# A change to a kernel

A Trainium2 kernel in raw Bass. Each change is traced through the code before it is run; then its result is given, and at the end why.

## The inputs

From the reference program:

~~~python
kernel_name = 'mk_cond_seq_d2_seqx_r4_4ecc62'
~~~

The reference program's inputs, by name, type and shape:

~~~text
x: float32 [16, 256, 256]
cond_1024: float32 [16, 256]
mask_BxS_bf1: bool [16, 256]
L0_cond_w_proj: float32 [512, 256]
L0_cond_b_proj: float32 [512]
L0_cond_rms_weight: float32 [256]
L1_cond_wq: float32 [256, 256]
L1_cond_bq: float32 [256]
L1_cond_wk: float32 [256, 256]
L1_cond_bk: float32 [256]
L1_cond_wv: float32 [256, 256]
L1_cond_bv: float32 [256]
L1_cond_wo: float32 [256, 256]
L1_cond_bo: float32 [256]
L1_cond_ln1_g: float32 [256]
L1_cond_ln1_b: float32 [256]
L1_cond_ada1_w: float32 [256, 512]
L1_cond_ada1_b: float32 [512]
L1_cond_ln2_g: float32 [256]
L1_cond_ln2_b: float32 [256]
L1_cond_ada2_w: float32 [256, 512]
L1_cond_ada2_b: float32 [512]
L1_cond_ff_w1: float32 [256, 1024]
L1_cond_ff_b1: float32 [1024]
L1_cond_ff_w2: float32 [1024, 256]
L1_cond_ff_b2: float32 [256]
~~~

## The kernel

This version passes the check below. Parts that the changes do not touch are left out, as marked.

~~~python
from contextlib import ExitStack
import numpy as np
import concourse.bass as bass
from concourse import mybir
F32 = mybir.dt.float32
F32R = mybir.dt.float32r
U8 = mybir.dt.uint8
ACT = mybir.ActivationFunctionType
ALU = mybir.AluOpType
AX = mybir.AxisListType
P = 128
NB, SEQ, D = 16, 256, 256
NH, HD = 16, 16
FF = 1024
NT = SEQ // P
KD = D // P
MF = FF // P
PAIRS = NH // 2
QUADS = NH // 4
STK = 64
VW = 32
EPS_RMS, EPS_LN, EPS_Q = 1e-6, 1e-5, 1e-5
ROUND = 1.5 * 2.0 ** 23
MASKED = 1e30
V_G, V_B, V_ADA, V_BV, V_F1, V_SPLIT, V_SEL = 0, 4, 8, 16, 18, 26, 27
V_ONE = V_SEL + NB
V_N = V_ONE + 1
R_QK, R_O, R_F, R_N = 0, 2 * D, 3 * D, 4 * D
SETUP_COND = 10
SETUP_WSUM = SETUP_COND + 1
SETUP_WQ = SETUP_WSUM + 2 * KD + 7
SETUP_EMB = SETUP_WQ + 4
SETUP_AFF = SETUP_EMB + 4
SETUP_ALL = SETUP_AFF + 5
PE_CT, PE_SUM, PE_EMB, PE_ADA = 1, 2, 3, 4
def build(nc, x_in, cond, cond_t, mask, wproj_t, rows48, vecs, bias_row, rope, ident_in,
          wqkv_in, wo_in, ada1_in, ada2_in, w1_in, w2_in, out):
    with ExitStack() as ctx:
        def sb(name, shape, dt=F32):
            return ctx.enter_context(nc.sbuf_tensor(name, shape, dt))
        def pb(name, shape):
            return ctx.enter_context(nc.psum_tensor(name, shape, F32))
        def sem(name):
            return ctx.enter_context(nc.semaphore(name))
        X = sb("X", [P, NB * NT, D])
        wqkv = sb("wqkv", [P, 2, KD, 3 * D], F32R)
        wo = sb("wo", [P, 2, KD, D], F32R)
        w2 = sb("w2", [P, 2, MF, D], F32R)
        w1_raw = sb("w1_raw", [P, KD, FF])
        vec = sb("vec", [P, V_N])
        rope_sb = sb("rope_sb", [P, 2, NT, HD])
        ident = sb("ident", [P, P])
        ones_r = sb("ones_r", [P, P], F32R)
        all_ones = sb("all_ones", [P, P])
        brow_r = sb("brow_r", [P, R_N], F32R)
        mask_u8 = sb("mask_u8", [P, NB, NT], U8)
        mask_f = sb("mask_f", [P, NB, NT])
        mask_b = sb("mask_b", [P, NB, NT])
        c_st = sb("c_st", [NB, 4])
        condT = sb("condT", [P, KD, NB])
        cqT = sb("cqT", [P, KD, 48])
        w_st = sb("w_st", [P, 4])
        r16 = sb("r16", [48, 3 * D])
        emb_r = sb("emb_r", [48, 2 * D], F32R)
        sel_b = sb("sel_b", [48, P], F32R)
# ... lines 66 to 71 left out
        bn = sb("bn", [P, NT, 6])
        mv = sb("mv", [P, NT, 2])
# ... lines 74 to 95 left out
        onT = sb("onT", [P, 2, KD, SEQ], F32R)
# ... lines 97 to 105 left out
        wo_raw = rot_flat[:, KD * 3 * D:KD * 4 * D].rearrange("p (k n) -> p k n", k=KD)
        w2_raw = oT[:].rearrange("p u g n -> p (u g n)").rearrange("p (m n) -> p m n", m=MF)
        w1 = tok[:].rearrange("p t a h s -> p (t a h s)").rearrange("p (a k n) -> p a k n", a=2, k=KD)
        g_f = [src.rearrange("p (u m n) -> p u m n", u=2, m=2)[:, u] for src in (
            qk[:].rearrange("p t n -> p (t n)"), rot_flat[:, 2 * NT * D:4 * NT * D]) for u in range(2)]
        g_h, g_l = qst, kst
        yout = rot_flat[:, 0:2 * NT * D].rearrange("p (u t n) -> p u t n", u=2, t=NT)
        s1 = pb("s1", [P, 2, NT, SEQ])
        s2 = pb("s2", [P, 2, NT, SEQ])
        po = pb("po", [P, 2 * SEQ])
        mb = [pb(f"mb{i}", [P, 512]) for i in range(3)]
        ld = {k: sem("ld_" + k) for k in ("wp", "c16", "ident", "ada", "small", "wqkv", "w2", "w1")}
        x_loaded = [sem("x_loaded0"), sem("x_loaded1")]
        zeroed = sem("zeroed")
        dve_setup = sem("dve_setup")
        act_setup = sem("act_setup")
        pool_setup = sem("pool_setup")
        pe_setup = sem("pe_setup")
        squared, rin_s, rin_ready, scaled, x1_ready = (sem(n) for n in ("squared", "rin_s", "rin_ready", "scaled", "x1_ready"))
        bn_s, mv_ready, rstd_s, rstd_ready, xh_ready = (sem(n) for n in ("bn_s", "mv_ready", "rstd_s", "rstd_ready", "xh_ready"))
        sel_ready, ab_done = sem("sel_ready"), sem("ab_done")
        xt_done, h_f, h_hi, hT_ready = (sem(n) for n in ("xt_done", "h_f", "h_hi", "hT_ready"))
        qk_done, rotated, summed, hi_ready, tok_ready = (sem(n) for n in ("qk_done", "rotated", "summed", "hi_ready", "tok_ready"))
        tq_done = [sem("tq_done0"), sem("tq_done1")]
        stk_ready = [sem("stk_ready0"), sem("stk_ready1")]
        s1_done, maxed, mt_done, mrow_ready = (sem(n) for n in ("s1_done", "maxed", "mt_done", "mrow_ready"))
        max_in = [sem("max_in0"), sem("max_in1")]
        s2_done, exped, pv_done, ot_ready = (sem(n) for n in ("s2_done", "exped", "pv_done", "ot_ready"))
        v_done, v_ready, vmask_ready = sem("v_done"), sem("v_ready"), sem("vmask_ready")
        bt_done, rec_ready, on_ready, ont_done, on_f, on_hi, ont_ready = (
            sem(n) for n in ("bt_done", "rec_ready", "on_ready", "ont_done", "on_f", "on_hi", "ont_ready"))
        wo_done, x2_ready = sem("wo_done"), sem("x2_ready")
        bn2_s, mv2_ready, rstd2_s, rstd2_ready, xh2_ready = (sem(n) for n in ("bn2_s", "mv2_ready", "rstd2_s", "rstd2_ready", "xh2_ready"))
        xt2_done, h2_f, h2_hi, h2T_ready, f1_done = (sem(n) for n in ("xt2_done", "h2_f", "h2_hi", "h2T_ready", "f1_done"))
        gelued, g_hi, g_ready, f2_done, y_ready = (sem(n) for n in ("gelued", "g_hi", "g_ready", "f2_done", "y_ready"))
        stored = [sem("stored0"), sem("stored1")]
        def ff_bank(m):
            return (s1, s2)[m // 4][:, m // 2 % 2, m % 2, :]
        def wait(eng, s, value):
            if not isinstance(value, int) or value > 0:
                eng.wait_ge(s, value)
        def pipeline(eng, iteration):
            for b in range(-3, 2):
                iteration(b, b % 2, b // 2)
            with eng.Fori(0, (NB - 5) // 2) as i:
                for u in range(2):
                    iteration(i * 2 + (2 + u), u, i + 1)
            for b in range(2 + (NB - 5) // 2 * 2, NB):
                iteration(b, b % 2, b // 2)
        def live(b):
            return not isinstance(b, int) or 0 <= b < NB
        def first(b):
            return isinstance(b, int) and b == -3
        def last(b):
            return isinstance(b, int) and b == NB - 1
        def feed_forward(eng, iteration):
            for n in range(1, 4):
                iteration(n, n % 2, n // 2)
            with eng.Fori(0, (NB - 5) // 2) as i:
                for u in range(2):
                    iteration(i * 2 + (4 + u), u, i + 2)
            for n in range(4 + (NB - 5) // 2 * 2, NB + 1):
                iteration(n, n % 2, n // 2)
        block = ctx.enter_context(nc.Block())
        def by(s, per, n):
            return lambda batch: (s, batch * per + n)
        USES = [(0, 1, by(stk_ready[1], 4, 1)), (1, 1, by(stk_ready[1], 4, 2)),
# ... lines 173 to 184 left out
        def bank(k):
            return mb[USES[k][0]]
# ... lines 187 to 197 left out
        def _(sp):
            sp.dma_start(c16, cond).then_inc(ld["c16"], 16)
            sp.dma_start(wp, wproj_t.rearrange("(k p) n -> p k n", p=P)).then_inc(ld["wp"], 16)
            sp.dma_start(ident[:], ident_in).then_inc(ld["ident"], 16)
            sp.dma_start(condT[:], cond_t.rearrange("(k p) n -> p k n", p=P)).then_inc(ld["ada"], 16)
            for n, a in enumerate((ada1_in, ada2_in)):
                sp.dma_start(ada_sb[n], a.rearrange("(k p) n -> p k n", p=P)).then_inc(ld["ada"], 16)
            sp.dma_start(r16[:], rows48).then_inc(ld["small"], 16)
            sp.dma_start(vec[:], vecs).then_inc(ld["small"], 16)
            sp.dma_start(rope_sb[:], rope).then_inc(ld["small"], 16)
            sp.dma_start(mask_u8[:], mask).then_inc(ld["small"], 16)
            sp.wait_ge(zeroed, 1)
            sp.dma_start(brow[0:1, :], bias_row).then_inc(ld["small"], 16)
            sp.dma_start(brow[32:33, :], bias_row).then_inc(ld["small"], 16)
            def load_x(b, par):
                sp.dma_start(X[:, bass.ds(b * NT, NT), :],
                             x_in[bass.ds(b * SEQ, SEQ), :].rearrange("(t p) n -> p t n", p=P)).then_inc(x_loaded[par], 16)
            load_x(0, 0)
            sp.dma_start(wqkv_raw, wqkv_in.rearrange("(k p) n -> p k n", p=P)).then_inc(ld["wqkv"], 16)
            load_x(1, 1)
            sp.dma_start(wo_raw, wo_in.rearrange("(k p) n -> p k n", p=P)).then_inc(ld["wqkv"], 16)
            sp.dma_start(w2_raw, w2_in.rearrange("(m p) n -> p m n", p=P)).then_inc(ld["w2"], 16)
            for b in (2, 3):
                sp.wait_ge(x_loaded[b % 2], 16)
                load_x(b, b % 2)
            sp.dma_start(w1_raw[:], w1_in.rearrange("(k p) n -> p k n", p=P)).then_inc(ld["w1"], 16)
            def maxima_to_stacks(par, u):
                for j in range(2):
                    sp.dma_start(qst[STK * j:STK * j + 1, par, 4 * u:4 * u + 4, :].bitcast(F32),
                                 mrow[32 * u + 4 * j:32 * u + 4 * j + 4, :].bitcast(F32)).then_inc(max_in[u], 16)
            def iteration(b, par, hb):
                if live(b):
                    wait(sp, mrow_ready, 2 * b + 2)
                    maxima_to_stacks(par, 1)
                if live(b) and live(b + 4):
                    wait(sp, x_loaded[par], (hb + 2) * 16)
                    load_x(b + 4, par)
                if live(b + 1):
                    wait(sp, mrow_ready, 2 * b + 3)
                    maxima_to_stacks(1 - par, 0)
            pipeline(sp, iteration)
            def store(n, par, hn):
                if live(n - 1):
                    wait(sp, y_ready, n)
                    sp.dma_start(out[bass.ds((n - 1) * SEQ, SEQ), :].rearrange("(t p) n -> p t n", p=P),
                                 yout[:, 1 - par]).then_inc(stored[1 - par], 16)
            feed_forward(sp, store)
            for s in stored:
                sp.wait_ge(s, 16 * NB // 2)
        @block.gpsimd
        def _(pool):
# ... lines 249 to 257 left out
            g.memset(val[:], 0.0).then_inc(zeroed, 1)
            pool.wait_ge(zeroed, 9)
            g.memset(tok[:, :, 0, :, 1:2].bitcast(F32), 1.0).then_inc(zeroed, 1)
            g.memset(tok[:, :, 1, :, 0:1].bitcast(F32), 1.0).then_inc(zeroed, 1)
            pool.wait_ge(zeroed, 11)
            def on_lower(n):
                if live(n):
                    wait(pool, on_hi, n + 1)
                    g.tensor_tensor(onT[:, 1], onf[:], onT[:, 0].bitcast(F32), ALU.subtract).then_inc(ont_ready, 1)
            def iteration(b, par, hb):
                f, s, l = b + 2, b + 1, b + 3
                def inverse_rms():
                    if live(l):
                        wait(pool, squared, l + 1)
                        g.tensor_tensor(ss2[:], ss[:], eps_rms[:], ALU.add).then_inc(rin_s, 1)
                        wait(pool, rin_s, l + 1)
                        wait(pool, scaled, l)
                        g.tensor_tensor(rin[:], ss2[:], neg_half[:, 0:NT], ALU.pow).then_inc(rin_ready, 1)
                if live(l):
                    wait(pool, ab_done, l)
                    g.tensor_copy(sel_b[:], vec[0:48, bass.ds(l + V_SEL, 1)].to_broadcast([48, P])).then_inc(sel_ready, 1)
                if isinstance(b, int) and b < 0:
                    inverse_rms()
                if live(f):
                    wait(pool, h_hi, f + 1)
                    g.tensor_tensor(hT[:, par, 1], hf[:], hT[:, par, 0].bitcast(F32), ALU.subtract).then_inc(hT_ready, 1)
                if not isinstance(b, int) or b >= 0:
                    inverse_rms()
                def add(t):
                    if live(f):
                        wait(pool, rotated, 2 * f + t + 1)
                        wait(pool, hi_ready, 2 * (f - 1) + t + 1)
                        g.tensor_tensor(qk[:, t, :], rot[:, t, 0, :], rot[:, t, 1, :], ALU.add).then_inc(summed, 1)
                if live(s):
                    wait(pool, pv_done, 4 * b)
                    for t in range(NT):
                        m = g.tensor_copy(val[:, 1 - par, t, :, HD:HD + 1],
                                          mask_f[:, bass.ds(s, 1), t:t + 1].to_broadcast([P, NH, 1]))
                    m.then_inc(vmask_ready, 1)
                if first(b):
                    for n, (w, raw) in enumerate(((wqkv[:], wqkv_raw), (wo[:], wo_raw), (w2[:], w2_raw))):
                        pool.wait_ge(act_setup, n + 1)
                        g.tensor_tensor(w[:, 1], raw, w[:, 0].bitcast(F32), ALU.subtract).then_inc(pool_setup, 1)
                def lower(t):
                    if live(f):
                        wait(pool, hi_ready, 2 * f + t + 1)
                        slots = tok[:, t].rearrange("p a h (s e) -> p a h s e", e=HD)
                        src = qk[:, t, :].rearrange("p (a h e) -> p a h e", a=2, e=HD)
                        g.tensor_tensor(slots[:, 0, :, 3, :], src[:, 0], slots[:, 0, :, 1, :].bitcast(F32), ALU.subtract)
                        g.tensor_tensor(slots[:, 1, :, 2, :], src[:, 1], slots[:, 1, :, 1, :].bitcast(F32), ALU.subtract)
                        g.tensor_copy(slots[:, 1, :, 0, 1:2],
                                      mask_b[:, bass.ds(f, 1), t:t + 1].to_broadcast([P, NH, 1])).then_inc(tok_ready, 1)
                add(0)
                lower(0)
                add(1)
                if live(l):
                    wait(pool, mv_ready, l + 1)
                    g.tensor_tensor(var2[:], mv[:, :, 1], eps_ln[:], ALU.add).then_inc(rstd_s, 1)
                    wait(pool, rstd_s, l + 1)
                    wait(pool, xh_ready, l)
                    g.tensor_tensor(rstd[:], var2[:], neg_half[:], ALU.pow).then_inc(rstd_ready, 1)
                lower(1)
                if last(b):
                    rstd2(0)
                    pool.wait_ge(act_setup, 4)
                    g.tensor_tensor(w1[:, 1], w1_raw[:], w1[:, 0].bitcast(F32), ALU.subtract).then_inc(pool_setup, 1)
                    h2_lower(0, 0)
                on_lower(b - 1)
            pool.wait_ge(ld["small"], 16 * 6)
            def rstd2(n):
                if live(n):
                    wait(pool, mv2_ready, n + 1)
                    g.tensor_tensor(var2[:], mv[:, :, 1], eps_ln[:], ALU.add).then_inc(rstd2_s, 1)
                    wait(pool, rstd2_s, n + 1)
                    wait(pool, xh2_ready, n)
                    g.tensor_tensor(rstd[:], var2[:], neg_half[:], ALU.pow).then_inc(rstd2_ready, 1)
            def h2_lower(n, par):
                if live(n):
                    wait(pool, h2_hi, n + 1)
                    g.tensor_tensor(hT[:, par, 1], hf[:], hT[:, par, 0].bitcast(F32), ALU.subtract).then_inc(h2T_ready, 1)
            def g_lower(n, par, i):
                if live(n):
                    wait(pool, g_hi, 4 * n + i + 1)
                    m = slice(2 * i, 2 * i + 2)
                    g.tensor_tensor(g_l[:, par, m, :], g_f[i], g_h[:, par, m, :].bitcast(F32), ALU.subtract).then_inc(g_ready, 1)
            def ff_iteration(n, par, hn):
                rstd2(n + 1)
                g_lower(n, par, 0)
                g_lower(n, par, 1)
                h2_lower(n + 1, 1 - par)
                g_lower(n, par, 2)
                g_lower(n, par, 3)
            pipeline(pool, iteration)
            rstd2(1)
            g_lower(0, 0, 0)
            h2_lower(1, 1)
            g_lower(0, 0, 1)
            on_lower(NB - 1)
            g_lower(0, 0, 2)
            g_lower(0, 0, 3)
            feed_forward(pool, ff_iteration)
        @block.scalar
        def _(act):
            def exp(b, p):
                if live(b):
                    wait(act, s2_done, 8 * b + p + 1)
                    if p % 2 == 0:
                        wait(act, pv_done, 4 * b + p // 2 - 1)
                    nc.scalar.activation(prob[:, (p // 2) % 2, 2 * (p % 2):2 * (p % 2) + 2].rearrange("p j t n -> p (j t n)"),
                                         s2[:].rearrange("p j t n -> p (j t n)"), ACT.Exp,
                                         scale=1.0 / float(np.sqrt(HD))).then_inc(exped, 1)
            def mix_out(b, par, g):
                if live(b):
                    wait(act, pv_done, 4 * b + g + 1)
                    wait(act, bt_done, 2 * (b - 1))
                    nc.scalar.copy(oT[:, par, g, :], po[:, 0:SEQ]).then_inc(ot_ready, 1)
            def stack(n, par, u, w):
                if live(n):
                    t, keys = w // 2, w % 2
                    src = bank((U_STK0, U_STK1)[u][w])[:].rearrange("p (i n) -> p i n", i=4)
                    wait(act, tq_done[u], 4 * n + w + 1)
                    wait(act, s2_done, 8 * (n - 2) + 4 * (u + 1))
                    nc.scalar.copy((qst, kst)[keys][:, par, 4 * u:4 * u + 4, t * P:(t + 1) * P], src).then_inc(stk_ready[u], 1)
            def hi(f, t):
                if live(f):
                    wait(act, summed, 2 * f + t + 1)
                    wait(act, tq_done[1], 4 * (f - 1) + 2 * t + 2)
                    slots = tok[:, t].rearrange("p a h (s e) -> p a h s e", e=HD)
                    src = qk[:, t, :].rearrange("p (a h o e) -> p a h o e", a=2, o=1, e=HD)
                    nc.scalar.copy(slots[:, 0, :, 1:3, :], src[:, 0].to_broadcast([P, NH, 2, HD]))
                    nc.scalar.copy(slots[:, 1, :, 1:4:2, :],
                                   src[:, 1].to_broadcast([P, NH, 2, HD])).then_inc(hi_ready, 1)
            def mix_affine(n):
                if live(n):
                    wait(act, ont_done, n + 1)
                    wait(act, ont_ready, n)
                    for k in range(KD):
                        a = nc.scalar.activation(onf[:, k, :], bank(U_ONT)[:, k * SEQ:(k + 1) * SEQ], ACT.Identity,
                                                 bias=vec[:, V_BV + k:V_BV + k + 1])
                    a.then_inc(on_f, 1)
            def affine2(n, src):
                if live(n):
                    wait(act, xt2_done, n + 1)
                    wait(act, h2T_ready, n)
                    for k in range(KD):
                        a = nc.scalar.activation(hf[:, k, :], src[:, k * SEQ:(k + 1) * SEQ], ACT.Identity,
                                                 bias=aff[:, 1, KD + k, bass.ds(n, 1)], scale=aff[:, 0, KD + k, bass.ds(n, 1)])
                    a.then_inc(h2_f, 1)
# ... lines 406 to 413 left out
            def ff_iteration(n, par, hn):
                gelu(n, 0)
                gelu(n, 1)
                affine2(n + 1, mb[1])
                gelu(n, 2)
                gelu(n, 3)
            def iteration(b, par, hb):
                f, s, l = b + 2, b + 1, b + 3
                if isinstance(b, int) and b == 0:
                    act.wait_ge(pool_setup, 3)
                exp(b, 0)
                mix_out(b - 1, 1 - par, 3)
                stack(s, 1 - par, 1, 0)
                stack(s, 1 - par, 1, 1)
                exp(b, 1)
                stack(s, 1 - par, 1, 2)
                stack(s, 1 - par, 1, 3)
                if live(l):
                    wait(act, x_loaded[1 - par], (hb + 2 + par) * 16)
                    wait(act, rin_ready, l)
                    for t in range(NT):
                        q = nc.scalar.activation(sq_junk[:, t, :], X[:, bass.ds(l * NT + t, 1), :].rearrange("p o n -> p (o n)"),
                                                 ACT.Square, scale=1.0 / float(np.sqrt(D)), accum_out=ss[:, t:t + 1])
                    q.then_inc(squared, 1)
                if first(b):
                    act.wait_ge(ld["wqkv"], 32)
                    nc.scalar.copy(wqkv[:, 0], wqkv_raw).then_inc(act_setup, 1)
                    nc.scalar.copy(wo[:, 0], wo_raw).then_inc(act_setup, 1)
                    act.wait_ge(ld["w2"], 16)
                    nc.scalar.copy(w2[:, 0], w2_raw).then_inc(act_setup, 1)
                    act.wait_ge(dve_setup, SETUP_AFF)
                exp(b, 2)
                if last(b):
                    affine2(0, x2_bank0)
                exp(b, 3)
                mix_out(b, par, 0)
                hi(f, 0)
                exp(b, 4)
                exp(b, 5)
                hi(f, 1)
                mix_affine(b - 1)
                mix_out(b, par, 1)
                stack(f, par, 0, 0)
                stack(f, par, 0, 1)
                exp(b, 6)
                stack(f, par, 0, 2)
                stack(f, par, 0, 3)
                exp(b, 7)
                mix_out(b, par, 2)
                if last(b + 1):
                    act.wait_ge(ld["w1"], 16)
                    act.wait_ge(tq_done[1], 4 * NB)
                    nc.scalar.copy(w1[:, 0], w1_raw[:]).then_inc(act_setup, 1)
                if last(b):
                    act.wait_ge(summed, 2 * NB)
                    act.wait_ge(tok_ready, 2 * NB)
                if live(l):
                    wait(act, xt_done, l + 1)
                    wait(act, hT_ready, l)
                    for k in range(KD):
                        a = nc.scalar.activation(hf[:, k, :], bank(U_XT)[:, k * SEQ:(k + 1) * SEQ], ACT.Identity,
                                                 bias=aff[:, 1, k, bass.ds(l, 1)], scale=aff[:, 0, k, bass.ds(l, 1)])
                    a.then_inc(h_f, 1)
# ... lines 477 to 486 left out
        def _(dve):
            v = nc.vector
            count = [0]
            def step(ins):
                count[0] += 1
                ins.then_inc(dve_setup, 1)
                dve.wait_ge(dve_setup, count[0])
# ... lines 494 to 507 left out
            assert count[0] == SETUP_WSUM
            dve.wait_ge(pe_setup, PE_CT)
            dve.wait_ge(zeroed, 3)
            for k in range(KD):
                for o in (0, 32):
                    step(v.tensor_copy(cqT[:, k, o:o + NB], mb[0][:, k * NB:(k + 1) * NB]))
            dve.wait_ge(pe_setup, PE_SUM)
            step(v.tensor_scalar(w_st[:, 1:2], mb[1][:, 0:1], 1.0 / (2 * D * D), EPS_Q, ALU.mult, ALU.max))
            step(v.reciprocal(w_st[:, 2:3], w_st[:, 1:2]))
# ... lines 517 to 522 left out
            dve.wait_ge(ld["small"], 16 * 6)
            dve.wait_ge(pe_setup, PE_EMB)
            step(v.tensor_tensor(emb, mb[2][0:48, :], r16[:, 0:2 * D], ALU.add))
            step(v.scalar_tensor_tensor(out=emb[:, 0:D], in0=emb[:, 0:D], scalar=1.0, in1=r16[:, 2 * D:3 * D],
# ... lines 527 to 530 left out
            assert count[0] == SETUP_EMB
            dve.wait_ge(pe_setup, PE_ADA)
            def column(c, n):
                return vec[:, c:c + n].rearrange("p (m o) -> p m o", o=1).to_broadcast([P, n, NB])
# ... lines 535 to 540 left out
            def setup_rest():
# ... lines 542 to 549 left out
                dve.wait_ge(pool_setup, 3)
            def maxima(s, p):
                if live(s):
                    u, i = p // 4, p % 4
                    wait(dve, s1_done, 8 * s + p + 1)
                    if i == 0:
                        wait(dve, mt_done, 2 * (s - 1) + u + 1)
                    dst = nmax[:, u].rearrange("p t (j i) -> p j t i", i=4)
                    v.tensor_reduce(dst[:, 8 * u:8 * u + 2, :, i:i + 1], s1[:], AX.X, ALU.max, negate=True).then_inc(maxed, 1)
            def maxima_row(n, u):
                if live(n):
                    wait(dve, mt_done, 2 * n + u + 1)
                    wait(dve, max_in[u], 32 * n)
                    v.tensor_copy(mrow[32 * u:32 * u + 8, :], bank((U_MT0, U_MT1)[u])[32 * u:32 * u + 8, 0:SEQ]).then_inc(mrow_ready, 1)
            def rotate(f, t):
                if live(f):
                    src = bank(U_QK[t])[:].rearrange("p (h e) -> p h e", e=HD)
                    swap = bank(U_QK[t])[:].rearrange("p (h i two) -> p h i two", i=HD // 2, two=2)[:, :, :, ::-1]
                    wait(dve, qk_done, 2 * f + t + 1)
                    wait(dve, summed, 2 * (f - 1) + t + 1)
                    v.tensor_tensor(rot[:, t, 0, :].rearrange("p (h e) -> p h e", e=HD), src,
                                    rope_sb[:, 0, t:t + 1, :].to_broadcast([P, 2 * NH, HD]), ALU.mult)
                    v.tensor_tensor(rot[:, t, 1, :].rearrange("p (h i two) -> p h i two", i=HD // 2, two=2), swap,
                                    rope_sb[:, 1, t:t + 1, :].rearrange("p o (i two) -> p o i two", two=2)
                                    .to_broadcast([P, 2 * NH, HD // 2, 2]), ALU.mult).then_inc(rotated, 1)
            def normalise(n, t):
                if live(n):
                    src = bank(U_BT[t])[:].rearrange("p (h e) -> p h e", e=VW)
                    wait(dve, bt_done, 2 * n + t + 1)
                    v.reciprocal(rec[:, t, :], src[:, :, HD]).then_inc(rec_ready, 1)
                    wait(dve, rec_ready, 2 * n + t + 1)
                    wait(dve, ont_done, n)
                    v.tensor_tensor(on[:, t, :].rearrange("p (h e) -> p h e", e=HD), src[:, :, 0:HD],
                                    rec[:, t, :].rearrange("p (h o) -> p h o", o=1).to_broadcast([P, NH, HD]),
                                    ALU.mult).then_inc(on_ready, 1)
            def on_upper(n):
                if live(n):
                    wait(dve, on_f, n + 1)
                    wait(dve, wo_done, n)
                    v.tensor_copy(onT[:, 0], onf[:]).then_inc(on_hi, 1)
            def residual(n):
                if live(n):
                    wait(dve, wo_done, n + 1)
                    x2 = X[:, bass.ds(n * NT, NT), :]
                    v.tensor_tensor(x2, bank(U_WO)[:].rearrange("p (t n) -> p t n", t=NT), x2, ALU.add).then_inc(x2_ready, 1)
            def iteration(b, par, hb):
                f, s, l = b + 2, b + 1, b + 3
                if live(f):
                    wait(dve, h_f, f + 1)
                    wait(dve, v_done, f - 1)
                    v.tensor_copy(hT[:, par, 0], hf[:]).then_inc(h_hi, 1)
                maxima(s, 0)
                if last(b):
                    norm2(0)
                residual(b - 2)
                maxima(s, 1)
                maxima_row(b, 1)
                maxima(s, 2)
                ab = bank(U_AB)[:].rearrange("p (ab o n) -> p ab o n", ab=2, o=1)
                if live(l):
                    wait(dve, rin_ready, l + 1)
                    wait(dve, ab_done, l + 1)
                    for t in range(NT):
                        x1 = X[:, bass.ds(l * NT + t, 1), :]
                        a = v.scalar_tensor_tensor(out=x1, in0=x1, scalar=rin[:, t:t + 1], in1=ab[:, 0],
                                                   op0=ALU.mult, op1=ALU.mult)
                    a.then_inc(scaled, 1)
                    wait(dve, scaled, l + 1)
                    x1 = X[:, bass.ds(l * NT, NT), :]
                    v.tensor_tensor(x1, x1, ab[:, 1].to_broadcast([P, NT, D]), ALU.add).then_inc(x1_ready, 1)
                rotate(f, 0)
                if live(l):
                    wait(dve, x1_ready, l + 1)
                    v.tensor_copy(wait_pad[:], ident[:, 0:1])
                    for t in range(NT):
                        a = v.bn_stats(bn[:, t, :], X[:, bass.ds(l * NT + t, 1), :].rearrange("p o n -> p (o n)"))
                    a.then_inc(bn_s, 1)
                    wait(dve, bn_s, l + 1)
                    v.tensor_copy(wait_pad[:], ident[:, 0:1])
                    for t in range(NT):
                        a = v.bn_aggr(mv[:, t, :], bn[:, t, :])
                    a.then_inc(mv_ready, 1)
                maxima(s, 3)
                normalise(b - 1, 0)
                if last(b):
                    h2_upper(0, 0)
                rotate(f, 1)
                maxima(s, 4)
                normalise(b - 1, 1)
                maxima_row(s, 0)
                if live(s):
                    wait(dve, v_done, s + 1)
                    wait(dve, pv_done, 4 * b)
                    for t in range(NT):
                        a = v.tensor_scalar(val[:, 1 - par, t, :, 0:HD],
                                            bank(U_V)[:, t * D:(t + 1) * D].rearrange("p (h e) -> p h e", e=HD),
                                            mask_f[:, bass.ds(s, 1), t], None, ALU.mult)
                    a.then_inc(v_ready, 1)
                maxima(s, 5)
                on_upper(b - 1)
                maxima(s, 6)
                if live(l):
                    wait(dve, rstd_ready, l + 1)
                    wait(dve, xt_done, l)
                    for t in range(NT):
                        a = v.tensor_scalar(xh[:, t, :], X[:, bass.ds(l * NT + t, 1), :].rearrange("p o n -> p (o n)"),
                                            mv[:, t, 0:1], rstd[:, t:t + 1], ALU.subtract, ALU.mult)
                    a.then_inc(xh_ready, 1)
                if first(b):
                    setup_rest()
                maxima(s, 7)
            def h2_upper(n, par):
                if live(n):
                    wait(dve, h2_f, n + 1)
                    wait(dve, f1_done, 4 * (n - 1))
                    v.tensor_copy(hT[:, par, 0], hf[:]).then_inc(h2_hi, 1)
            def norm2(n):
                if live(n):
# ... lines 668 to 677 left out
                    for t in range(NT):
                        a = v.tensor_scalar(xh[:, t, :], X[:, bass.ds(n * NT + t, 1), :].rearrange("p o n -> p (o n)"),
                                            mv[:, t, 0:1], rstd[:, t:t + 1], ALU.subtract, ALU.mult)
                    a.then_inc(xh2_ready, 1)
            def g_upper(n, par, i):
                if live(n):
                    if i == 0:
                        wait(dve, f2_done, n - 1)
                    wait(dve, gelued, 4 * n + i + 1)
                    v.tensor_copy(g_h[:, par, 2 * i:2 * i + 2, :], g_f[i]).then_inc(g_hi, 1)
            def ff_iteration(n, par, hn):
                norm2(n + 1)
                g_upper(n, par, 0)
                g_upper(n, par, 1)
                h2_upper(n + 1, 1 - par)
                g_upper(n, par, 2)
                g_upper(n, par, 3)
                if live(n - 1):
                    wait(dve, f2_done, n)
                    wait(dve, stored[1 - par], (hn - 1 + par) * 16)
                    v.tensor_tensor(yout[:, 1 - par], mb[2 * (1 - par)][:].rearrange("p (t n) -> p t n", t=NT),
                                    X[:, bass.ds((n - 1) * NT, NT), :], ALU.add).then_inc(y_ready, 1)
            pipeline(dve, iteration)
            norm2(1)
            residual(NB - 2)
            normalise(NB - 1, 0)
            normalise(NB - 1, 1)
            dve.wait_ge(s2_done, 8 * NB)
            g_upper(0, 0, 0)
            h2_upper(1, 1)
            g_upper(0, 0, 1)
            on_upper(NB - 1)
# ... lines 710 to 715 left out
        def _(pe):
            def mm(o, lhs, rhs, start=True, stop=True):
                return nc.tensor.matmul(o, lhs, rhs, start=start, stop=stop, skip_group_check=True)
            def mm3(o, lhs, rhs, start=True, stop=True):
                mm(o, lhs[0], rhs[0], start, False)
                mm(o, lhs[0], rhs[1], False, False)
                return mm(o, lhs[1], rhs[0], False, stop)
            pe.wait_ge(ld["ident"], 16)
            pe.wait_ge(dve_setup, SETUP_COND)
            for k in range(KD):
                a = nc.tensor.transpose(mb[0][:, k * NB:(k + 1) * NB], cq16[:, k * P:(k + 1) * P], ident[0:NB, 0:NB])
            a.then_inc(pe_setup, 1)
            pe.wait_ge(zeroed, 3)
            pe.wait_ge(dve_setup, SETUP_WSUM)
            mm(mb[1][:, 0:1], all_ones[:], w_st[:, 0:1]).then_inc(pe_setup, 1)
            pe.wait_ge(ld["ada"], 48)
            for n in range(2):
                if n == 1:
                    pe.wait_ge(dve_setup, SETUP_WQ)
                    for k in range(KD):
                        a = mm(mb[2][0:48, :], cqT[:, k, :], wpq[:, k, :], k == 0, k == KD - 1)
                    a.then_inc(pe_setup, 1)
                for m in range(4):
                    c = (m // KD * 2 + n) * KD + m % KD
                    for k in range(KD):
                        a = mm(po[:, c * NB:(c + 1) * NB], ada_sb[n][:, k, m * P:(m + 1) * P],
                               condT[:, k, :], k == 0, k == KD - 1)
            a.then_inc(pe_setup, 1)
            pe.wait_ge(dve_setup, SETUP_EMB)
            def scores(b, par, p):
                if live(b):
                    if p % 4 == 0:
                        wait(pe, max_in[p // 4], 32 * (b + 1))
                    wait(pe, exped, 8 * b + p)
                    for t in range(NT):
                        for j in range(2):
                            r = slice(STK * j, STK * (j + 1))
                            a = mm(s2[:, j, t, :], kst[r, par, p, t * P:(t + 1) * P], qst[r, par, p, :])
                    a.then_inc(s2_done, 1)
            def scores_for_max(s, par, p):
                if live(s):
                    if p % 4 == 0:
                        wait(pe, stk_ready[p // 4], 4 * (s + 1))
                    wait(pe, maxed, 8 * s + p)
                    for t in range(NT):
                        for j in range(2):
                            r = slice(STK * j, STK * (j + 1))
                            a = mm(s1[:, j, t, :], qst[r, par, p, t * P:(t + 1) * P], kst[r, par, p, :])
                    a.then_inc(s1_done, 1)
            def mix(b, par, g):
                if live(b):
# ... lines 767 to 771 left out
                    for t in range(NT):
                        for j in range(4):
                            a = mm(po[VW * j:VW * (j + 1), 0:SEQ], val[:, par, t, 4 * g + j, :], prob[:, g % 2, j, t, :],
                                   t == 0, t == NT - 1)
                    a.then_inc(pv_done, 1)
            def stack(b, n, u, w):
                if live(n):
                    t, keys, k = w // 2, w % 2, (U_STK0, U_STK1)[u][w]
                    if u == 0 and keys == 0:
                        wait(pe, tok_ready, 2 * n + t + 1)
                    bank_free(pe, b, k)
                    src = tok[:, t, keys].rearrange("p (i j) s -> p i (j s)", j=2).bitcast(F32)
                    for i in range(4):
                        a = nc.tensor.transpose(bank(k)[:, i * P:(i + 1) * P], src[:, 4 * u + i, :], ident[:])
                    a.then_inc(tq_done[u], 1)
            def maxima_t(b, n, u):
                if live(n):
                    k = (U_MT0, U_MT1)[u]
                    wait(pe, maxed, 8 * n + 4 * (u + 1))
                    bank_free(pe, b, k)
                    for t in range(NT):
                        a = nc.tensor.transpose(bank(k)[:, t * P:(t + 1) * P], nmax[:, u, t, :], ident[:])
                    a.then_inc(mt_done, 1)
            def project_qk(b, f, par, t):
                if live(f):
                    if isinstance(f, int) and f == 0:
                        pe.wait_ge(dve_setup, SETUP_ALL)
                        pe.wait_ge(pool_setup, 2)
                    if t == 0:
                        wait(pe, hT_ready, f + 1)
                    bank_free(pe, b, U_QK[t])
                    for k in range(KD):
                        mm3(bank(U_QK[t])[:], [hT[:, par, a, k, t * P:(t + 1) * P] for a in (0, 1)],
                            [wqkv[:, a, k, 0:2 * D] for a in (0, 1)], k == 0, False)
                    mm(bank(U_QK[t])[:], ones_r[:], brow_r[:, R_QK:R_QK + 2 * D], False, True).then_inc(qk_done, 1)
            def project_v(b, s, par):
                if live(s):
                    bank_free(pe, b, U_V)
                    for t in range(NT):
                        for k in range(KD):
                            a = mm3(bank(U_V)[:, t * D:(t + 1) * D], [hT[:, par, a, k, t * P:(t + 1) * P] for a in (0, 1)],
                                    [wqkv[:, a, k, 2 * D:3 * D] for a in (0, 1)], k == 0, k == KD - 1)
                    a.then_inc(v_done, 1)
            def mix_back(b, n, par, t):
                if live(n):
                    wait(pe, ot_ready, 4 * n + 4)
                    bank_free(pe, b, U_BT[t])
                    for g in range(QUADS):
                        a = nc.tensor.transpose(bank(U_BT[t])[:, g * P:(g + 1) * P], oT[:, par, g, t * P:(t + 1) * P], ident[:])
                    a.then_inc(bt_done, 1)
# ... lines 822 to 828 left out
                                                    on[:, t, k * P:(k + 1) * P], ident[:])
                    a.then_inc(ont_done, 1)
            def project_out(b, n):
                if live(n):
                    wait(pe, ont_ready, n + 1)
                    bank_free(pe, b, U_WO)
                    for t in range(NT):
                        o = bank(U_WO)[:, t * D:(t + 1) * D]
                        for k in range(KD):
                            mm3(o, [onT[:, a, k, t * P:(t + 1) * P] for a in (0, 1)], [wo[:, a, k, :] for a in (0, 1)],
                                k == 0, False)
                        a = mm(o, ones_r[:], brow_r[:, R_O:R_O + D], False, True)
                    a.then_inc(wo_done, 1)
            def rows_ab(b, l):
                if live(l):
                    wait(pe, sel_ready, l + 1)
                    bank_free(pe, b, U_AB)
                    mm(bank(U_AB)[:], sel_b[:], emb_r[:]).then_inc(ab_done, 1)
            def x_t(b, l):
                if live(l):
                    wait(pe, xh_ready, l + 1)
                    bank_free(pe, b, U_XT)
                    for k in range(KD):
# ... lines 852 to 855 left out
            def iteration(b, par, hb):
                f, s, l, odd = b + 2, b + 1, b + 3, 1 - par
                def attend(p):
                    scores(b, par, p)
                    scores_for_max(s, odd, p)
                    if p == 0:
                        mix(b - 1, odd, 3)
                    elif p % 2 == 0:
                        mix(b, par, p // 2 - 1)
                    if last(b) and p >= 5 and p < 7:
                        pe.wait_ge(pool_setup, 4)
                        ff1(0, 0, p - 5)
                attend(0)
                stack(b, s, 1, 0)
                stack(b, s, 1, 1)
                attend(1)
                stack(b, s, 1, 2)
                stack(b, s, 1, 3)
                maxima_t(b, b, 1)
                if last(b):
                    x2_t(0, x2_bank0)
                attend(2)
                rows_ab(b, l)
                project_qk(b, f, par, 0)
                mix_back(b, b - 1, odd, 0)
                attend(3)
                project_qk(b, f, par, 1)
                mix_back(b, b - 1, odd, 1)
                attend(4)
                maxima_t(b, s, 0)
                project_v(b, s, odd)
                attend(5)
                mix_t(b, b - 1)
                stack(b, f, 0, 0)
                stack(b, f, 0, 1)
                attend(6)
                stack(b, f, 0, 2)
                stack(b, f, 0, 3)
                attend(7)
                project_out(b, b - 1)
                x_t(b, l)
            def x2_t(n, dst):
                if live(n):
                    wait(pe, xh2_ready, n + 1)
                    wait(pe, h2_f, n)
                    for k in range(KD):
# ... lines 902 to 905 left out
            def ff1(n, par, i):
                if live(n):
                    if i == 0:
                        wait(pe, h2T_ready, n + 1)
                    wait(pe, gelued, 4 * (n - 1) + i + 1)
                    for m in (2 * i, 2 * i + 1):
                        for k in range(KD):
                            a = mm3(ff_bank(m), [w1[:, a, k, m * P:(m + 1) * P] for a in (0, 1)],
                                    [hT[:, par, a, k, :] for a in (0, 1)], k == 0, k == KD - 1)
                    a.then_inc(f1_done, 1)
            def ff2(n, par, t, half):
                if live(n):
                    if t == 0:
                        wait(pe, g_ready, 4 * n + 2 * half + 2)
                        if half == 0:
                            wait(pe, y_ready, n - 1)
                    o = mb[2 * par][:, t * D:(t + 1) * D]
                    for m in range(4 * half, 4 * half + 4):
                        mm3(o, [g[:, par, m, t * P:(t + 1) * P] for g in (g_h, g_l)], [w2[:, a, m, :] for a in (0, 1)],
                            m == 0, False)
                    if half:
                        a = mm(o, ones_r[:], brow_r[:, R_F:R_F + D], False, True)
                        if t:
                            a.then_inc(f2_done, 1)
            def ff_iteration(n, par, hn):
                for i in range(4):
                    ff1(n, par, i)
                    if isinstance(n, int) and n == 1:
                        if i == 0:
                            project_out(NB, NB - 1)
                        elif i == 2:
                            pe.wait_ge(x2_ready, NB)
                    ff2(n - 1, 1 - par, i // 2, i % 2)
                    if i == 1:
                        x2_t(n + 1, mb[1])
# ... lines 941 to 949 left out
def kernel(**inputs):
# ... lines 951 to 953 left out
    def columns(v):
        return v.reshape(-1, P).T
# ... lines 956 to 992 left out
    for name, v in ins.items():
        arrays[f"in_{name}"] = v = np.ascontiguousarray(v)
        args.append(nc.dram_tensor(f"in_{name}", v.shape, mybir.dt.from_np(v.dtype), kind="ExternalInput").ap())
    args.append(nc.dram_tensor("out_0", (NB * SEQ, D), F32, kind="ExternalOutput").ap())
# ... lines 997 to 1000 left out
~~~

## The check

Each version is built for the chip and then run in the instruction-level simulator with its race detector on. The run must end, and the outputs must be finite and agree with the reference within bounds. A version can fail by a data race, a semaphore race, a deadlock, NaN or inf, wrong values, a read of memory that it has not written, or a refusal by the build. The simulator fills memory that was never written with NaN and refuses most reads of bytes that still belong to an earlier tile.

## Change 1, to the kernel above

~~~diff
--- before.py
+++ after.py
@@ -32,7 +32,7 @@
 SETUP_EMB = SETUP_WQ + 4
 SETUP_AFF = SETUP_EMB + 4
 SETUP_ALL = SETUP_AFF + 5
-PE_CT, PE_SUM, PE_EMB, PE_ADA = 1, 2, 3, 4
+PE_CT, PE_SUM, PE_EMB, PE_ADA, PE_BIAS = 1, 2, 3, 4, 5
 def build(nc, x_in, cond, cond_t, mask, wproj_t, rows48, vecs, bias_row, rope, ident_in,
           wqkv_in, wo_in, ada1_in, ada2_in, w1_in, w2_in, out):
     with ExitStack() as ctx:
@@ -53,6 +53,7 @@
         ones_r = sb("ones_r", [P, P], F32R)
         all_ones = sb("all_ones", [P, P])
         brow_r = sb("brow_r", [P, R_N], F32R)
+        bias_sb = sb("bias_sb", [P, 2, D])
         mask_u8 = sb("mask_u8", [P, NB, NT], U8)
         mask_f = sb("mask_f", [P, NB, NT])
         mask_b = sb("mask_b", [P, NB, NT])
@@ -120,6 +121,7 @@
         dve_setup = sem("dve_setup")
         act_setup = sem("act_setup")
         pool_setup = sem("pool_setup")
+        bias_ready, bo_added, b2_added = sem("bias_ready"), sem("bo_added"), sem("b2_added")
         pe_setup = sem("pe_setup")
         squared, rin_s, rin_ready, scaled, x1_ready = (sem(n) for n in ("squared", "rin_s", "rin_ready", "scaled", "x1_ready"))
         bn_s, mv_ready, rstd_s, rstd_ready, xh_ready = (sem(n) for n in ("bn_s", "mv_ready", "rstd_s", "rstd_ready", "xh_ready"))
@@ -276,12 +278,12 @@
                 if live(l):
                     wait(pool, ab_done, l)
                     g.tensor_copy(sel_b[:], vec[0:48, bass.ds(l + V_SEL, 1)].to_broadcast([48, P])).then_inc(sel_ready, 1)
-                if isinstance(b, int) and b < 0:
+                if first(b):
                     inverse_rms()
                 if live(f):
                     wait(pool, h_hi, f + 1)
                     g.tensor_tensor(hT[:, par, 1], hf[:], hT[:, par, 0].bitcast(F32), ALU.subtract).then_inc(hT_ready, 1)
-                if not isinstance(b, int) or b >= 0:
+                if not first(b):
                     inverse_rms()
                 def add(t):
                     if live(f):
@@ -294,10 +296,18 @@
                         m = g.tensor_copy(val[:, 1 - par, t, :, HD:HD + 1],
                                           mask_f[:, bass.ds(s, 1), t:t + 1].to_broadcast([P, NH, 1]))
                     m.then_inc(vmask_ready, 1)
+                add(0)
+                add(1)
                 if first(b):
                     for n, (w, raw) in enumerate(((wqkv[:], wqkv_raw), (wo[:], wo_raw), (w2[:], w2_raw))):
                         pool.wait_ge(act_setup, n + 1)
                         g.tensor_tensor(w[:, 1], raw, w[:, 0].bitcast(F32), ALU.subtract).then_inc(pool_setup, 1)
+                if live(f):
+                    if isinstance(f, int) and f == 0:
+                        pool.wait_ge(bias_ready, 1)
+                    wait(pool, xh_ready, f + 1)
+                    x1 = X[:, bass.ds(f * NT, NT), :]
+                    g.tensor_tensor(x1, x1, bias_sb[:, 0:1, :].to_broadcast([P, NT, D]), ALU.add).then_inc(bo_added, 1)
                 def lower(t):
                     if live(f):
                         wait(pool, hi_ready, 2 * f + t + 1)
@@ -307,9 +317,7 @@
                         g.tensor_tensor(slots[:, 1, :, 2, :], src[:, 1], slots[:, 1, :, 1, :].bitcast(F32), ALU.subtract)
                         g.tensor_copy(slots[:, 1, :, 0, 1:2],
                                       mask_b[:, bass.ds(f, 1), t:t + 1].to_broadcast([P, NH, 1])).then_inc(tok_ready, 1)
-                add(0)
                 lower(0)
-                add(1)
                 if live(l):
                     wait(pool, mv_ready, l + 1)
                     g.tensor_tensor(var2[:], mv[:, :, 1], eps_ln[:], ALU.add).then_inc(rstd_s, 1)
@@ -340,6 +348,11 @@
                     wait(pool, g_hi, 4 * n + i + 1)
                     m = slice(2 * i, 2 * i + 2)
                     g.tensor_tensor(g_l[:, par, m, :], g_f[i], g_h[:, par, m, :].bitcast(F32), ALU.subtract).then_inc(g_ready, 1)
+            def add_b2(n):
+                if live(n):
+                    wait(pool, xh2_ready, n + 1)
+                    x2 = X[:, bass.ds(n * NT, NT), :]
+                    g.tensor_tensor(x2, x2, bias_sb[:, 1:2, :].to_broadcast([P, NT, D]), ALU.add).then_inc(b2_added, 1)
             def ff_iteration(n, par, hn):
                 rstd2(n + 1)
                 g_lower(n, par, 0)
@@ -347,6 +360,7 @@
                 h2_lower(n + 1, 1 - par)
                 g_lower(n, par, 2)
                 g_lower(n, par, 3)
+                add_b2(n)
             pipeline(pool, iteration)
             rstd2(1)
             g_lower(0, 0, 0)
@@ -355,6 +369,7 @@
             on_lower(NB - 1)
             g_lower(0, 0, 2)
             g_lower(0, 0, 3)
+            add_b2(0)
             feed_forward(pool, ff_iteration)
         @block.scalar
         def _(act):
@@ -449,8 +464,8 @@
                 mix_out(b, par, 0)
                 hi(f, 0)
                 exp(b, 4)
+                hi(f, 1)
                 exp(b, 5)
-                hi(f, 1)
                 mix_affine(b - 1)
                 mix_out(b, par, 1)
                 stack(f, par, 0, 0)
@@ -590,6 +605,7 @@
             def residual(n):
                 if live(n):
                     wait(dve, wo_done, n + 1)
+                    wait(dve, bo_added, n + 1)
                     x2 = X[:, bass.ds(n * NT, NT), :]
                     v.tensor_tensor(x2, bank(U_WO)[:].rearrange("p (t n) -> p t n", t=NT), x2, ALU.add).then_inc(x2_ready, 1)
             def iteration(b, par, hb):
@@ -617,23 +633,27 @@
                     wait(dve, scaled, l + 1)
                     x1 = X[:, bass.ds(l * NT, NT), :]
                     v.tensor_tensor(x1, x1, ab[:, 1].to_broadcast([P, NT, D]), ALU.add).then_inc(x1_ready, 1)
+                if isinstance(f, int) and f == 0:
+                    dve.wait_ge(pe_setup, PE_BIAS)
+                    v.tensor_copy(bias_sb[:].rearrange("p a n -> p (a n)"),
+                                  s1[:, 0].rearrange("p t n -> p (t n)")).then_inc(bias_ready, 1)
                 rotate(f, 0)
-                if live(l):
-                    wait(dve, x1_ready, l + 1)
-                    v.tensor_copy(wait_pad[:], ident[:, 0:1])
-                    for t in range(NT):
-                        a = v.bn_stats(bn[:, t, :], X[:, bass.ds(l * NT + t, 1), :].rearrange("p o n -> p (o n)"))
-                    a.then_inc(bn_s, 1)
-                    wait(dve, bn_s, l + 1)
-                    v.tensor_copy(wait_pad[:], ident[:, 0:1])
-                    for t in range(NT):
-                        a = v.bn_aggr(mv[:, t, :], bn[:, t, :])
-                    a.then_inc(mv_ready, 1)
                 maxima(s, 3)
                 normalise(b - 1, 0)
                 if last(b):
                     h2_upper(0, 0)
                 rotate(f, 1)
+                if live(l):
+                    wait(dve, x1_ready, l + 1)
+                    v.tensor_copy(wait_pad[:], ident[:, 0:1])
+                    for t in range(NT):
+                        a = v.bn_stats(bn[:, t, :], X[:, bass.ds(l * NT + t, 1), :].rearrange("p o n -> p (o n)"))
+                    a.then_inc(bn_s, 1)
+                    wait(dve, bn_s, l + 1)
+                    v.tensor_copy(wait_pad[:], ident[:, 0:1])
+                    for t in range(NT):
+                        a = v.bn_aggr(mv[:, t, :], bn[:, t, :])
+                    a.then_inc(mv_ready, 1)
                 maxima(s, 4)
                 normalise(b - 1, 1)
                 maxima_row(s, 0)
@@ -694,6 +714,7 @@
                 g_upper(n, par, 3)
                 if live(n - 1):
                     wait(dve, f2_done, n)
+                    wait(dve, b2_added, n)
                     wait(dve, stored[1 - par], (hn - 1 + par) * 16)
                     v.tensor_tensor(yout[:, 1 - par], mb[2 * (1 - par)][:].rearrange("p (t n) -> p t n", t=NT),
                                     X[:, bass.ds((n - 1) * NT, NT), :], ALU.add).then_inc(y_ready, 1)
@@ -754,6 +775,8 @@
                     a.then_inc(s2_done, 1)
             def scores_for_max(s, par, p):
                 if live(s):
+                    if isinstance(s, int) and s == 0 and p == 0:
+                        pe.wait_ge(bias_ready, 1)
                     if p % 4 == 0:
                         wait(pe, stk_ready[p // 4], 4 * (s + 1))
                     wait(pe, maxed, 8 * s + p)
@@ -796,6 +819,7 @@
                 if live(f):
                     if isinstance(f, int) and f == 0:
                         pe.wait_ge(dve_setup, SETUP_ALL)
+                        mm(s1[:, 0].rearrange("p t n -> p (t n)"), ones_r[:], brow_r[:, R_O:R_N]).then_inc(pe_setup, 1)
                         pe.wait_ge(pool_setup, 2)
                     if t == 0:
                         wait(pe, hT_ready, f + 1)
@@ -835,9 +859,8 @@
                     for t in range(NT):
                         o = bank(U_WO)[:, t * D:(t + 1) * D]
                         for k in range(KD):
-                            mm3(o, [onT[:, a, k, t * P:(t + 1) * P] for a in (0, 1)], [wo[:, a, k, :] for a in (0, 1)],
-                                k == 0, False)
-                        a = mm(o, ones_r[:], brow_r[:, R_O:R_O + D], False, True)
+                            a = mm3(o, [onT[:, a, k, t * P:(t + 1) * P] for a in (0, 1)], [wo[:, a, k, :] for a in (0, 1)],
+                                    k == 0, k == KD - 1)
                     a.then_inc(wo_done, 1)
             def rows_ab(b, l):
                 if live(l):
@@ -921,12 +944,10 @@
                             wait(pe, y_ready, n - 1)
                     o = mb[2 * par][:, t * D:(t + 1) * D]
                     for m in range(4 * half, 4 * half + 4):
-                        mm3(o, [g[:, par, m, t * P:(t + 1) * P] for g in (g_h, g_l)], [w2[:, a, m, :] for a in (0, 1)],
-                            m == 0, False)
-                    if half:
-                        a = mm(o, ones_r[:], brow_r[:, R_F:R_F + D], False, True)
-                        if t:
-                            a.then_inc(f2_done, 1)
+                        a = mm3(o, [g[:, par, m, t * P:(t + 1) * P] for g in (g_h, g_l)], [w2[:, a, m, :] for a in (0, 1)],
+                                m == 0, m == MF - 1)
+                    if half and t:
+                        a.then_inc(f2_done, 1)
             def ff_iteration(n, par, hn):
                 for i in range(4):
                     ff1(n, par, i)
~~~

### Trace

**Step 1. The hunks in order.**
- Constants: `PE_BIAS = 5`, a fifth level of `pe_setup`.
- New SBUF `bias_sb` `[P, 2, D]` F32, 2048 bytes per partition.
- New semaphores `bias_ready`, `bo_added`, `b2_added`.
- Pool `inverse_rms` goes ahead of `hT_ready` only in b=-3; at b=-2 and -1 it now follows.
- Pool `add(0)`, `add(1)` come before the weight splits and `lower(0)`; a new in-place add of `bias_sb[:, 0]` to X[f].
- Pool `add_b2(n)`, in `ff_iteration` and once for n=0.
- Act: `hi(f, 1)` ahead of `exp(b, 5)`.
- DVE: `residual` waits on `bo_added`; s1 is copied to `bias_sb` at f=0; the bn block moves behind `rotate(f, 1)`; y waits on `b2_added`.
- PE: `bias_ready` gate before the first `scores_for_max`; a bias matmul into `s1[:, 0]`; the bias matmuls leave `project_out` and `ff2`.

**Step 2. Shape and legality of the bias matmul.** `brow_r[:, R_O:R_N]` is columns 512 to 1024, so 512 columns: bo in 512..767, b2 in 768..1023. `s1[:, 0]` is NT*SEQ = 512 fp32 = 2048 bytes, one bank, within the single-bank limit of the Trainium skill's PSUM page. The flattened `(t n)` view is contiguous. `start=True` overwrites, so no stale data is added. The operands have the form of the removed matmuls, `ones_r[:], brow_r[...]`, so the sum over rows is the same row value on every partition. `bias_sb` flattened as `(a n)` gives a=0 bo and a=1 b2, which match `0:1` and `1:2`.

**Step 3. Is brow_r written before that read?** The matmul follows `pe.wait_ge(dve_setup, SETUP_ALL)`. The body of setup_rest is partly left out. The old QK bias read had this wait plus `pool_setup` 2; the latter's printed increments write only the lower halves of wqkv, wo, w2 and w1. Nothing printed puts brow_r or ones_r behind it. The new read therefore rests on SETUP_ALL.

**Step 4. The count on `pe_setup`.** PE increments: transposes 1, sum 2, embedding 3, ada 4, bias 5. All come from PE in program order, so `PE_BIAS` = 5 is met by the bias matmul alone.

**Step 5. Can the b=-2 start lock?** DVE at b=-2 (f=0, l=1) waits `h_f` 1, given by Act at the end of b=-3, and makes `h_hi` 1. Pool then makes `hT_ready` 1 and, after `squared` 2, `rin_ready` 2. Act's Square for l=1 waits only `x_loaded` and `rin_ready` 1, so the moved `inverse_rms` finds it. DVE waits `ab_done` 2; PE reaches `rows_ab` with `sel_ready` 2, which Pool issued first. DVE then waits `pe_setup` 5. PE is next at `project_qk(-2, 0, …)`: SETUP_ALL came from DVE's `setup_rest()` in b=-3, and the matmul has no further wait. DVE copies and raises `bias_ready`. No cycle. At b=-1, `h_hi` 2 is again the first thing DVE makes, ahead of its `rin_ready` 3 wait.

**Step 6. Does anything overwrite s1 during the copy?** PE's next use of s1 is `scores_for_max(0, …, 0)` at b=-1, behind `pe.wait_ge(bias_ready, 1)`. At b=-2, s=-1 is not live. Between them PE writes mb banks. DVE may read PSUM and write F32 to SBUF, so the copy is legal.

**Step 7. Is Pool's in-place add to X[f] ordered?** Accesses to X[n] before it: load, Act's Square, DVE's two x1 writes, bn_stats, and the xh reads. Pool waits `xh_ready, f + 1`; DVE issues bn_stats and xh before that increment, and VectorE is strict FIFO. Square completed before `squared`, which led to `rin_ready` and DVE's work. For f=0 the wait is 1, given at b=-3; for f=15 (b=13) it is 16, given at b=12. The add touches only SBUF, which GpSimd may access, with `[P,1,D]` broadcast to `[P,2,D]`. The first read of `bias_sb` follows `pool.wait_ge(bias_ready, 1)`.

After it, `residual(n)` waits `bo_added, n + 1` besides `wo_done, n + 1`. In the middle, b=6 handles n=4 and needs 5, while Pool's iteration 6 makes the ninth. For n=15 it needs 16, made at b=13. The LN input stays without bo, since xh is read first, and x2 includes it.

**Step 8. Does Pool's `add(1)` ahead of `lower(0)` close a loop?** It needs `rotated` 2f+2. DVE reaches `rotate(f, 1)` after x1, `rotate(f, 0)`, `maxima(s, 3)` and `normalise(b-1, 0)`. These need Pool's `sel_ready` and `rin_ready`, issued already, `s1_done` from `attend(3)`, and `bt_done` from `mix_back(…, 0)`. `attend(3)` needs `exped` 8b+3. None needs `lower` of this f. USES and bank_free are left out, so bank releases cannot be listed. The moved bn block is no obstacle to `rotate(f, 1)`, having gone behind it. The qk[:, 1] overwrite still waits `hi_ready` 2f, and the previous `lower(1)` is ordered before it through `tok_ready` 2f, which PE's `stack` waits for, then `qk_done` 2f+2 and `rotated` 2f+2.

**Step 9. Act's `hi(f, 1)` before `exp(b, 5)`.** It waits `summed` 2f+2 and `tq_done[1]` 4f. The latter comes from `stack(b, s, 1, 3)`, right after `attend(1)`. The former needs `project_qk(…, 1)` behind `attend(3)`, for which `exped` 8b+3 suffices; Act has already issued `exp(b, 4)`. No path found needs exp 5: `attend(5)` waits `exped` 8b+5, which exp 4 supplies. `mix_affine(b-1)` needs `ont_done` b after `attend(5)`, also reachable.

**Step 10. The moved bn block.** It keeps both waits (`x1_ready`, `bn_s`) and both pads. Its consumer, Pool's var2, waits `mv_ready, l + 1` after `lower(0)`, which needs Act's `hi(f, 0)`. DVE next waits `rstd_ready` after `maxima(s, 6)`. Pool gets there through `hi_ready` 2f+1 and `mv_ready`, neither of which depends on later DVE work. mv and bn keep their order on DVE.

**Step 11. `add_b2`.** For n=0 the wait is `xh2_ready` 1, made in the last attention iteration. In ff n it is n+1, and `norm2(n)` is called in ff n-1; ff 15 needs 16, made in ff 14. y in ff n waits `b2_added, n`: n=1 needs 1; n=9 needs 9; n=16 needs 16, from Pool's ff 15. norm2 is partly left out, but its printed xh reads precede `xh2_ready`. y adds f2 plus x2 plus b2. `live(16)` suppresses an extra add.

**Step 12. Flags after the removed matmuls.** `project_out` now ends with `mm3(…, k == KD - 1)`, and `a` is bound for `wo_done`. In `ff2`, `m == MF - 1` falls in half 1; `f2_done` fires once, at half=1, t=1. The t=1 start clears bits only, and the t=0 half is complete, so its data stays.

**Step 13. Space and semaphores.** Three semaphores are added to fewer than a hundred printed, against the 256 on the core, of which some are reserved. `bias_sb` adds 2 KiB. Other allocations are left out, so the total cannot be formed, a residual risk.

**Step 14. Weighing.** No fault was found in order, count or value. The riskiest new access is Pool's in-place add to X[f], closed by `wait(pool, xh_ready, f + 1)` before it and `wait(dve, bo_added, n + 1)` after it. Remaining doubts are the unseen bank releases and the unseen SBUF total. The version is expected to pass.

Verdict before the run: it passes the check (chance of passing: 86 in 100).

### Result

The version failed with a data race.

~~~text
PsumBankConflict: PSUM bank conflict (core 0): DVE READ(s1) and the earlier PE WRITE(s1) both use PSUM bank 0, partitions 0-31, and nothing orders them: the earlier instruction is PE instruction #36 and engine DVE is only synchronized with PE instructions through #28.
Prior Instruction I-3030 :  PE Matmult wait:S[dve_setup]>=35 out=[dt.float32@s1_set:[[1024, 128], [1, 512]]] in=[dt.float32r@brow_r_set+512:[[1024, 128], [1, 512]], dt.float32r@ones_r_set:[[128, 128], [1, 128]]] start_tensor_calc=True stop_tensor_calc=True tile_size=(128, 128) tile_position=(0, 0)  update:S[pe_setup]++1
Current Instruction I-1977 : DVE TensorCopy wait:S[pe_setup]>=5 out=[dt.float32@bias_sb_set:[[512, 128], [1, 512]]] in=[dt.float32@s1_set:[[1024, 128], [1, 512]]]  update:S[bias_ready]++1
~~~

## Trying a fix

The message puts the bias matmul, I-3030, at PE #36 and says that DVE, reading bank 0 of s1 in I-1977, is synchronized only through #28, although the copy itself waits for pe_setup>=5. The printed increments of pe_setup are four in setup and this one, so the trace's count of five follows from the printed lines; why the wait carries no order to #36 cannot be recounted from them, and likely rests on a left-out line or on how the checker credits that count. The change hangs the s1 read on that level alone. A repair can supply an order through a later PE instruction. qk_done 2 is one: both QK projections follow the bias matmul on PE, and rotate(f, 1) already relies on it. Placed behind that rotate, the copy still precedes every printed reuse of s1.

~~~diff
--- before.py
+++ after.py
@@ -33,5 +33,5 @@
 SETUP_AFF = SETUP_EMB + 4
 SETUP_ALL = SETUP_AFF + 5
-PE_CT, PE_SUM, PE_EMB, PE_ADA, PE_BIAS = 1, 2, 3, 4, 5
+PE_CT, PE_SUM, PE_EMB, PE_ADA = 1, 2, 3, 4
 def build(nc, x_in, cond, cond_t, mask, wproj_t, rows48, vecs, bias_row, rope, ident_in,
           wqkv_in, wo_in, ada1_in, ada2_in, w1_in, w2_in, out):
@@ -634,8 +634,4 @@
                     x1 = X[:, bass.ds(l * NT, NT), :]
                     v.tensor_tensor(x1, x1, ab[:, 1].to_broadcast([P, NT, D]), ALU.add).then_inc(x1_ready, 1)
-                if isinstance(f, int) and f == 0:
-                    dve.wait_ge(pe_setup, PE_BIAS)
-                    v.tensor_copy(bias_sb[:].rearrange("p a n -> p (a n)"),
-                                  s1[:, 0].rearrange("p t n -> p (t n)")).then_inc(bias_ready, 1)
                 rotate(f, 0)
                 maxima(s, 3)
@@ -644,4 +640,8 @@
                     h2_upper(0, 0)
                 rotate(f, 1)
+                if isinstance(f, int) and f == 0:
+                    dve.wait_ge(qk_done, 2)
+                    v.tensor_copy(bias_sb[:].rearrange("p a n -> p (a n)"),
+                                  s1[:, 0].rearrange("p t n -> p (t n)")).then_inc(bias_ready, 1)
                 if live(l):
                     wait(dve, x1_ready, l + 1)
@@ -820,5 +820,5 @@
                     if isinstance(f, int) and f == 0:
                         pe.wait_ge(dve_setup, SETUP_ALL)
-                        mm(s1[:, 0].rearrange("p t n -> p (t n)"), ones_r[:], brow_r[:, R_O:R_N]).then_inc(pe_setup, 1)
+                        mm(s1[:, 0].rearrange("p t n -> p (t n)"), ones_r[:], brow_r[:, R_O:R_N])
                         pe.wait_ge(pool_setup, 2)
                     if t == 0:
~~~

The copy now follows two completed QK projections, both behind the bias matmul in PE order. No lock appears: PE reaches them without bias_ready, and Pool waits for bias_ready only after add(1), which the earlier rotate feeds. PE's next write to s1 stays behind bias_ready. The remaining risk is that the unexplained gap between #36 and #28 has a source that this order does not close, or that it hid a second fault. Chance of passing: 66 in 100.

The patched version passed the check.

The pass bears out the order through `qk_done` 2. It agrees with the cause given below but does not by itself single it out, and the patched version was not run on a chip. The patch cures the race, but the duplicate matmul stays, and the copy waits for the whole t = 1 projection. "Four in setup and this one" is false: the fifth increment is followed by a sixth. "Both QK projections follow the bias matmul" fails for the repeat, which follows the t = 0 projection. "Likely rests on a left-out line" was a wrong guess, and "cannot be recounted from them" is false: the two printed calls of `project_qk` account for the gap. The guard in `project_qk` is the other place to mend.

## Why change 1 failed

`project_qk(b, f, par, t)` is called twice with f = 0, for t = 0 and t = 1. The guard `if isinstance(f, int) and f == 0:` does not test t, so the new bias matmul into `s1[:, 0]` is emitted twice. Before the change the guard held only waits, and repeating those did no harm.

Six matmuls from two `mm3` calls and one QK bias matmul stand between them, so the second comes eight after the first. That is the distance from #28 to #36. The first raises `pe_setup` to 5 and releases the copy; the second raises it to 6, and nothing orders its write with that read. In the patched version `qk_done` 2 comes after both.

The rule is on the Trainium skill's PSUM page: TensorE and VectorE on one bank and quadrant at once raise `PSUM_COLLISION`, with mostly wrong reads. Writing the same values again does not excuse the overlap. A chip run could therefore be harmed when the two overlap (not run).

The trace in hindsight. Step 4 went wrong. It counted "bias 5" and said the value is met "by the bias matmul alone", without multiplying the guarded block by its call sites. Both printed calls of `project_qk` have f = 0 at b = -2.

Step 6 carried the error on: "Between them PE writes mb banks" leaves out the second write to s1, which comes before the t = 1 projection. Step 5 followed only the t = 0 call, which is enough for its finding of no lock but did not bring the repeat to light. The wait `bias_ready` in `scores_for_max` protects the copy from the score matmuls, not from this repeat. The final step then named Pool's add to X as the riskiest access and missed the PSUM bank shared by PE and DVE.

To carry over. When a write or an increment is put under a guard that held only waits, list every call that satisfies the guard. A repeated `wait_ge` on a semaphore that only rises is harmless, but a repeated matmul writes the PSUM bank again, possibly after its consumer has been released.
